# A change to a kernel

A Trainium2 kernel in raw Bass. Each change is traced through the code before it is run; then its result is given, and at the end why.

## The inputs

From the reference program:

~~~python
kernel_name = 'mk_xattn_seq_d1_seqx_r2_80a393'
~~~

The reference program's inputs, by name, type and shape:

~~~text
x: float32 [16, 512, 512]
ctx_1024: float32 [16, 512, 512]
L0_xattn_Wq: float32 [512, 512]
L0_xattn_bq: float32 [512]
L0_xattn_Wk: float32 [512, 512]
L0_xattn_bk: float32 [512]
L0_xattn_Wv: float32 [512, 512]
L0_xattn_bv: float32 [512]
L0_xattn_Wo: float32 [512, 512]
L0_xattn_bo: float32 [512]
L0_xattn_ln1_g: float32 [512]
L0_xattn_ln1_b: float32 [512]
L0_xattn_W1: float32 [512, 2048]
L0_xattn_b1: float32 [2048]
L0_xattn_W2: float32 [2048, 512]
L0_xattn_b2: float32 [512]
L0_xattn_ln2_g: float32 [512]
L0_xattn_ln2_b: float32 [512]
~~~

## The kernel

This version passes the check below. Parts that the changes do not touch are left out, as marked.

~~~python
import numpy as np
import concourse.bass as bass
from concourse import mybir
from contextlib import ExitStack
F32 = mybir.dt.float32
F32R = mybir.dt.float32r
BF16 = mybir.dt.bfloat16
U32 = mybir.dt.uint32
F16 = mybir.dt.float16
ALU = mybir.AluOpType
ACT = mybir.ActivationFunctionType
AX_X = mybir.AxisListType.X
P = 128
# ... lines 14 to 20 left out
class Item:
    def __init__(self, n, parity):
        self.n, self.parity = n, parity
def due(window, slot, slots, items, first, span=1):
    n, parity = window
    for back in range(BACK + 1):
        k = slot + slots * back - first
        if 0 <= k < span:
            at = n - back if back else n
            if not isinstance(at, int) or 0 <= at < items:
                yield Item(at, (parity - back) % 2), k
def after_first(steps):
    return [(item, k) for item, k in steps if not (isinstance(item.n, int) and item.n == 0)]
def wait_for(eng, sem, per, item, c):
    if isinstance(item.n, int):
        if per * item.n + c > 0:
            eng.wait_ge(sem, per * item.n + c)
    else:
        eng.wait_ge(sem, item.n * per + c if c else item.n * per)
def wait_for_all(eng, *waits):
    values = []
    for sem, per, item, c in waits:
        if isinstance(item.n, int):
            values.append(per * item.n + c)
        else:
            values.append(eng.snap(eng.to_reg(item.n * per + c)))
    for (sem, _, item, _), value in zip(waits, values):
        if not isinstance(item.n, int) or value > 0:
            eng.wait_ge(sem, value)
def run_windows(eng, items, emit, peeled=BACK):
    for w in range(peeled):
        emit((w, w % 2))
    with eng.Fori(0, (items - peeled) // 2) as pair:
        for parity in range(2):
            emit((pair * 2 + (peeled + parity), parity))
# ... lines 56 to 91 stand in the diff
    GROUPS = HEADS // 4
    HD = D // HEADS
    QT = S // P
    VW = 3 * HD + 2
    SLOTS = 12 * GROUPS
# ... lines 97 to 103 stand in the diff
    LIN = 32
    OUT = LIN + 4
    MAX_AT = LIN + 25
    ROW_AT = MAX_AT + 11
    ST_AT = ROW_AT + 6
    PV_AT = ST_AT + 3
    UNITS = [("v", 0), ("v", 1), ("k", 0), ("q", 0), ("v", 2), ("k", 1), ("q", 1), ("v", 3),
             ("k", 2), ("q", 2), ("k", 3), ("q", 3)]
# ... lines 112 to 120 stand in the diff
    ST_UNITS = [((0, 0),), ((1, 0), (3, 3 * P)), ((2, 0),)]
    ST_WIDTH = [4 * P, 4 * P, 2 * P]
    FIRST = [("v", None), ("c", None), ("k", LIN + 1), ("q", LIN + 5)]
    NCHUNK = 2 * KT
    CONSTS = 5 + 6 + 3 + 2
    RAW = KT
    PROBS = 4
    with ExitStack() as stack:
        def sb(name, shape, dt):
            return stack.enter_context(nc.sbuf_tensor(name, shape, dt))
        def sem(name):
            return stack.enter_context(nc.semaphore(name))
        with ExitStack() as place:
            place.enter_context(nc.sbuf_tensor("first_at", [P, 4, KT, S], F32))
            first = place.enter_context(nc.sbuf_tensor("first", [P, len(FIRST), KT, S], F32))
        acts = {"c": sb("ctxT", [P, 2, KT, S], F32R), "x": sb("xT", [P, 2, KT, S], F32R)}
        stage = sb("stage", [P, 2, 2, 2, S], F32R)
        probs = sb("probs", [P, PROBS, S], F32)
        prob_hi = sb("prob_hi", [P, 4, S], F16)
        prob_lo = sb("prob_lo", [P, 4, S], F16)
        W = {w: sb(f"w{w}", [P, 2, KT, D], F32R) for w in "vkq"}
        heads = sb("heads", [P, GROUPS, 2, 4, S], F32R)
        raw = sb("raw", [P, RAW, D], F32)
# ... lines 144 to 147 left out
        rows = sb("rows", [P, 2, 32], F32)
        osum = sb("osum", [P, QT, HD], F32)
        onorm = sb("onorm", [P, 2, QT, 4, HD], F32)
        bias = {"k": sb("bk", [P, GROUPS], F32), "q": sb("bq", [P, GROUPS], F32)}
# ... lines 152 to 156 left out
        lin_ps = stack.enter_context(nc.psum_tensor("lin_ps", [P, 2, 512], F32))
        max_ps = stack.enter_context(nc.psum_tensor("max_ps", [P, 2, 512], F32))
        st_ps = stack.enter_context(nc.psum_tensor("st_ps", [P, 2, 512], F32))
# ... lines 160 to 164 left out
        raw_loaded = [sem(f"raw_loaded{i}") for i in range(RAW)]
        hi_done = sem("hi_done")
        lo_done = sem("lo_done")
# ... lines 168 to 186 left out
        def chunk_of(kind, j):
            return {"c": 3 * KT, "x": 4 * KT}[kind] + j
# ... lines 189 to 193 left out
        block = stack.enter_context(nc.Block())
        @block.sync
        def _(sp):
            sources = {"v": weights["v"], "c": cT[0], "k": weights["k"], "q": weights["q"]}
            for g, (kind, _) in enumerate(FIRST):
# ... lines 199 to 204 left out
                if kind == "k":
                    sp.wait_ge(consts, 1)
                    sp.dma_start(ctx_rows.rearrange("(b s) d -> b s d", s=S)[:, 0, :],
# ... lines 208 to 213 stand in the diff
                return a[bass.ds(sp.snap(item.n), 1), j * P:(j + 1) * P, :].rearrange("a p s -> (a p) s")
            def emit(window):
                for s in range(SLOTS):
                    if isinstance(window[0], int) and (window[0], s) == (B + 1, EARLY):
                        sp.wait_ge(lin_step, SLOTS * B)
# ... lines 219 to 242 stand in the diff
                                         (st_done, SLOTS, item, 12 * t + 12 - SLOTS))
                            for part in range(3):
                                for i in range(4):
                                    four = stage[32 * i:32 * i + 32, t % 2, :, :, :].rearrange("p a b n -> p (a b) n")
                                    pick = (four[:, 0:3:2, :], four[:, 1:3, :], four[:, 0:4:3, :])[part]
# ... lines 248 to 256 stand in the diff
                            wait_for_all(sp, (lo_done, NCHUNK, item, chunk_of("c", j) + 1))
                            sp.dma_start(raw[:, j, :], src).then_inc(raw_loaded[j], 16)
                    for t in range(GROUPS):
                        for item, _ in due(window, s, SLOTS, B, PV_AT + 12 * t + 14):
                            f = t * P
                            if isinstance(item.n, int):
# ... lines 263 to 266 left out
                            src = onorm[:, t % 2, :, :, :].rearrange("p q h d -> p q (h d)")
                            wait_for_all(sp, (o_out, HEADS, item, 4 * t + 4))
                            sp.dma_start(dst[1:P, 0, :], src[1:P, 0, :]).then_inc(stored[t % 2], 16)
                            sp.dma_start(dst[:, 1:QT, :], src[:, 1:QT, :]).then_inc(stored[t % 2], 16)
                    for t in range(GROUPS):
                        for item, _ in due(window, s, SLOTS, B, ROW_AT + 12 * t):
                            wait_for_all(sp, (rows_ready, GROUPS, item, t + 1))
                            both = heads[96:98, t, 0, :, :].bitcast(F32).rearrange("p h (q a n) -> p (h q) a n",
                                                                                   a=P // 32, n=32)
# ... lines 276 to 285 stand in the diff
            zeros = vf[:, 0:P // 2].bitcast(BF16)
            pool.memset(onorm[0:B, 0, :, :, :].rearrange("p q h d -> p (q h d)"), 0.0).then_inc(consts, 1)
            pool.memset(vf[:, 0:P // 2], 0.0).then_inc(consts, 1)
# ... lines 289 to 308 left out
            def emit(window):
                for s in range(SLOTS):
                    for item, k in due(window, s, SLOTS, B, ST_AT, SLOTS):
# ... lines 312 to 314 left out
                        pool.tensor_tensor(prob_lo[:, k % 4, 0:w], probs[:, k % PROBS, 0:w],
                                           prob_hi[:, k % 4, 0:w], ALU.subtract).then_inc(pl_done, 1)
            run_windows(pool, B, emit)
# ... lines 318 to 324 stand in the diff
                act.activation(parts[:, 0, :], src, ACT.Copy).then_inc(hi_done, 1)
            for kind, at in FIRST:
                if at is None:
                    first_split(kind, split_first)
            act.wait_ge(const_loaded, 32)
            def emit(window):
                for s in range(SLOTS):
                    for kind, at in FIRST:
                        if isinstance(window[0], int) and (window[0], s) == (0, at):
                            first_split(kind, split_first)
                    for n, (kind, t) in enumerate(UNITS):
                        if kind == "v":
                            for item, _ in due(window, s, SLOTS, B, OUT + 4 * n):
                                wait_for(act, lin_step, SLOTS, item, 4 * n + 4)
                                wait_for(act, pv_done, SLOTS, item, 1 - SLOTS)
                                act.activation(V[:, item.parity, t, :, HD:2 * HD],
                                               lin_ps[:, n % 2, :].rearrange("p (h d) -> p h d", d=HD), ACT.Copy
                                               ).then_inc(v_hi, 1)
                            for item, _ in due(window, s, SLOTS, B, OUT + 4 * n + 1):
                                wait_for(act, lin_out, len(UNITS), item, n + 1)
                                act.activation(V[:, item.parity, t, :, 2 * HD:3 * HD],
# ... lines 346 to 353 left out
                    for j in range(KT):
                        for item, _ in after_first(due(window, s, SLOTS, B, CTX_SPLIT + 2 * j)):
# ... lines 356 to 372 left out
        def _(dve):
            def split(item, kind, j):
                wait_for(dve, hi_done, NCHUNK, item, chunk_of(kind, j) + 1)
                dve.tensor_tensor(acts[kind][:, 1, j, :], raw[:, j, :], acts[kind][:, 0, j, :], ALU.subtract
                                  ).then_inc(lo_done, 1)
            def split_first(n, src, parts):
                dve.wait_ge(hi_done, n + 1)
                dve.tensor_tensor(parts[:, 1, :], src, parts[:, 0, :], ALU.subtract).then_inc(lo_done, 1)
            for kind, at in FIRST:
# ... lines 382 to 401 stand in the diff
                dve.wait_ge(bounds.step, 3)
                dve.scalar_tensor_tensor(out=value[:, 3:4], in0=w1, scalar=evac[:, 0:1], in1=b1,
                                         op0=ALU.mult, op1=ALU.add).then_inc(bounds.step, 1)
# ... lines 405 to 419 left out
                dve.tensor_tensor(evac[:, 0:1], evac[:, 2:3], scale[:, 3:4], ALU.mult).then_inc(bounds.ready, 1)
            def emit(window):
                for s in range(SLOTS):
# ... lines 423 to 441 stand in the diff
                            wait_for(dve, max_read, NMAX * GROUPS, item, NMAX * (t + 1))
                            wait_for(dve, rows_ready, GROUPS, item, t)
                            by_head = maxima[:, t % 2, :, :].rearrange("p q h -> p h q")
# ... lines 445 to 447 left out
                            dve.scalar_tensor_tensor(out=lo.bitcast(F32R), in0=by_head, scalar=-1.0, in1=hi,
                                                     op0=ALU.mult, op1=ALU.subtract).then_inc(neg_step, 1)
                            wait_for(dve, neg_step, 2 * GROUPS, item, 2 * t + 2)
                            wait_for(dve, rows_loaded[t % 2], 128, item, 64 * (t // 2))
                            dve.transpose(rows[:, t % 2, :].bitcast(U32),
                                          negmax_parts[:, :, :, :].rearrange("p c h q -> p (c h q)").bitcast(U32)
                                          ).then_inc(rows_ready, 1)
                    for j in range(KT):
                        for item, _ in after_first(due(window, s, SLOTS, B, CTX_SPLIT + 2 * j + 2)):
# ... lines 457 to 459 left out
                    for n, (kind, t) in enumerate(UNITS):
                        if kind == "v":
                            vr = vf[:, :].rearrange("p (h d) -> p h d", d=HD)
                            for item, _ in due(window, s, SLOTS, B, OUT + 4 * n):
                                wait_for(dve, v_hi, QT, item, t + 1)
                                wait_for(dve, v_lo, QT, item, t)
                                dve.tensor_tensor(vr, lin_ps[:, n % 2, :].rearrange("p (h d) -> p h d", d=HD),
                                                  V[:, item.parity, t, :, HD:2 * HD], ALU.subtract
                                                  ).then_inc(lin_out, 1)
                            for item, _ in due(window, s, SLOTS, B, OUT + 4 * n + 2):
                                wait_for(dve, v_mid, QT, item, t + 1)
                                dve.tensor_tensor(V[:, item.parity, t, :, 0:HD], vr,
                                                  V[:, item.parity, t, :, 2 * HD:3 * HD], ALU.subtract
                                                  ).then_inc(v_lo, 1)
                        else:
                            qk = "qk".index(kind)
                            for item, _ in due(window, s, SLOTS, B, OUT + 4 * n):
                                wait_for(dve, kq_hi, len(KQ_INDEX), item, KQ_INDEX[kind, t] + 1)
                                dve.scalar_tensor_tensor(out=stage[:, t % 2, qk, 1, :], in0=lin_ps[:, n % 2, :],
                                                         scalar=bias[kind][:, t:t + 1], in1=stage[:, t % 2, qk, 0, :],
                                                         op0=ALU.add, op1=ALU.subtract).then_inc(lin_out, 1)
                    for t in range(GROUPS):
                        for item, k in due(window, s, SLOTS, B, MAX_AT + 12 * t, 12):
                            if k < NMAX:
                                q, hs = MAX_UNITS[k]
# ... lines 485 to 496 left out
                                for a, h in enumerate(hs):
                                    last = dve.tensor_tensor_reduce(
                                        out=scores[:, a, :], in0=scores[:, a, :], in1=mask_q[:, S - w:S], scale=1.0,
                                        scalar=MASKED, op0=ALU.add, op1=ALU.max, accum_out=maxima[:, t % 2, q, h:h + 1])
                                last.then_inc(max_read, 1)
                    for h in range(HEADS):
                        t, i = h // 4, h % 4
                        o = o_ps[:, h % 2, 0:QT * VW].rearrange("p (q w) -> p q w", w=VW)
                        for item, _ in due(window, s, SLOTS, B, PV_AT + 3 * h + 3):
                            wait_for(dve, pv_done, SLOTS, item, 3 * h + 3)
                            wait_for(dve, o_out, HEADS, item, h)
                            dve.tensor_reduce(osum[:, :, :],
                                              o[:, :, 0:3 * HD].rearrange("p q (c d) -> p q d c", c=3),
                                              AX_X, ALU.add).then_inc(o_step, 1)
# ... lines 511 to 522 left out
        def _(pe):
            pe.wait_ge(consts, CONSTS)
            def scores_for_max(item, t, k):
                q, hs = MAX_UNITS[k]
# ... lines 527 to 535 left out
                for a, i in enumerate(hs):
                    last = pe.matmul(max_ps[:, bank, a * w:(a + 1) * w], heads[0:96, t, 0, i, q * P:(q + 1) * P],
                                     heads[0:96, t, 1, i, 0:w], start=(q > 0 and a == 0), stop=(a == len(hs) - 1),
                                     skip_group_check=True)
                last.then_inc(max_done, 1)
            def linear(window, s):
                for n, (kind, t) in enumerate(UNITS):
                    a = acts["x" if kind == "q" else "c"]
                    for item, j in due(window, s, SLOTS, B, LIN + 4 * n, 4):
                        first = isinstance(item.n, int) and item.n == 0
                        if n == 0 and first:
                            pe.wait_ge(lo_done, KT + j + 1)
                        elif n in (0, UNITS.index(("q", 0))):
                            wait_for(pe, lo_done, NCHUNK, item, chunk_of("cx"[n > 0], j) + 1)
                        elif first and (kind, t) == ("k", 0) and j == 0:
                            pe.wait_ge(lo_done, 3 * KT)
                        if j == 0:
                            wait_for(pe, lin_out, len(UNITS), item, n - 1)
                        for m, (aw, aa) in enumerate(((0, 0), (0, 1), (1, 0))):
                            if kind == "v":
                                last = pe.matmul(lin_ps[:, n % 2, :], a[:, aw, j, t * P:(t + 1) * P],
                                                 W[kind][:, aa, j, :], start=(j == 0 and m == 0),
                                                 stop=(j == KT - 1 and m == 2))
                            else:
                                last = pe.matmul(lin_ps[:, n % 2, :], W[kind][:, aw, j, t * P:(t + 1) * P],
                                                 a[:, aa, j, :], start=(j == 0 and m == 0),
                                                 stop=(j == KT - 1 and m == 2))
                        last.then_inc(lin_step, 1)
# ... lines 564 to 568 left out
            def transposed_scores(window, s, opens):
                for item, k in due(window, s, SLOTS, B, ST_AT, SLOTS):
# ... lines 571 to 575 left out
                    for m, (kt, at) in enumerate(ST_UNITS[c]):
                        w = S - kt * P
                        last = pe.matmul(st_ps[:, k % 2, at:at + w], heads[0:98, t, 1, i, kt * P:(kt + 1) * P],
                                         heads[0:98, t, 0, i, kt * P:S], start=(opens and m == 0), stop=not opens,
                                         skip_group_check=True)
                    if not opens:
                        last.then_inc(st_done, 1)
            def values(window, s):
                for item, k in due(window, s, SLOTS, B, PV_AT, SLOTS):
# ... lines 585 to 590 left out
                    for m, (kt, at) in enumerate(ST_UNITS[c]):
                        for q in range(kt, QT):
# ... lines 593 to 597 left out
                            last = pe.matmul(o[:, HD:3 * HD + 1], prob_lo[:, k % 4, col:col + P],
                                             v[:, HD:3 * HD + 1], start=False, stop=(c == 2),
                                             skip_group_check=True)
                    last.then_inc(pv_done, 1)
            def masks(window, s, opens):
                for item, k in due(window, s, SLOTS, B, ST_AT, SLOTS):
# ... lines 604 to 607 left out
                    last = pe.matmul(tiles, identb[:, :], mask_k[:, 0:len(unit), :] if k % 3 else mask_k0[:, :, :],
                                     start=opens, stop=not opens, skip_group_check=True)
                    if not opens:
                        last.then_inc(st_done, 1)
# ... lines 612 to 629 left out
class Early:
    def __init__(self, nc, stack, d, ff):
        self.RAW, self.U, self.bytes = 4, 2, 0
        with ExitStack() as place:
            def sb(name, shape):
                self.bytes += 4 * int(np.prod(shape[1:]))
                return place.enter_context(nc.sbuf_tensor(name, shape, F32))
            self.raw = sb("raw2", [P, self.RAW, d])
            self.o_in = sb("o_in", [P, self.U, d])
            self.x_in = sb("x_in", [P, self.U, d])
            self.vec = {v: sb("vec_" + v, [P, d]) for v in FRONT_VECTORS + BACK_VECTORS}
            self.b1c = sb("b1c", [P, ff // P])
            self.bvc = sb("bvc", [P, d // P])
        self.stored = [stack.enter_context(nc.semaphore(f"stored{i}")) for i in range(2)]
        self.raw_loaded = [stack.enter_context(nc.semaphore(f"w_loaded{i}")) for i in range(self.RAW)]
        self.o_loaded = [stack.enter_context(nc.semaphore(f"o_loaded{u}")) for u in range(self.U)]
        self.x_loaded = stack.enter_context(nc.semaphore("x_loaded"))
        self.front_loaded = stack.enter_context(nc.semaphore("front_loaded"))
        self.back_loaded = stack.enter_context(nc.semaphore("back_loaded"))
    def load_blocks(self, sp, u, rows, loaded):
        for b in range(P // 32):
            src = rows.rearrange("(a t) (j b f) -> b t j a f", t=32, f=32, b=P // 32)[b]
            dst = self.o_in[32 * b:32 * b + 32, u, :].rearrange("t (j a f) -> t j a f", f=32, a=P // 32)
            sp.dma_start(dst, src).then_inc(loaded[u], 16)
# ... lines 654 to 657 left out
    def load(self, sp, ctx_rows, x, wo, b1, bv, vectors):
        T = self.U * P
        self.load_tokens(sp, ctx_rows[0:T, :], x[0:T, :])
        for n in range(self.RAW):
            sp.dma_start(self.raw[:, n, :], wo[n * P:(n + 1) * P, :]).then_inc(self.raw_loaded[n], 16)
        for names, loaded in ((FRONT_VECTORS, self.front_loaded), (BACK_VECTORS, self.back_loaded)):
            for v in names:
                sp.dma_start(self.vec[v][:, :], vectors[v].rearrange("(a n) -> a n", a=1).to_broadcast([P, x.shape[1]])
                             ).then_inc(loaded, 16)
        sp.dma_start(self.b1c[:, :], b1).then_inc(self.front_loaded, 16)
        sp.dma_start(self.bvc[:, :], bv).then_inc(self.front_loaded, 16)
def feed(nc, ctx_rows, all_stored, x, wo, w1, w2, early, out, bounds):
    N, D = x.shape
    FF = w1.shape[1]
    KT, FT = D // P, FF // P
    U = early.U
    T = U * P
    CHUNKS = N // T
    SLOTS = FT
    assert early.RAW == KT
    assert D == 512 and FT == 16 and N % T == 0 and CHUNKS % 2 == 0 and CHUNKS > BACK
    LOAD = 0
    ADD_BO = 2
    OTR = 2
    PROJ = 5
    RES = 7
# ... lines 684 to 695 stand in the diff
        def sem(name):
            return stack.enter_context(nc.semaphore(name))
        sb("early", [P, early.bytes], mybir.dt.uint8)
        raw, o_in, x_in, vec, b1c, bvc = early.raw, early.o_in, early.x_in, early.vec, early.b1c, early.bvc
        raw_loaded, o_loaded, x_loaded = early.raw_loaded, early.o_loaded, early.x_loaded
        front_loaded, back_loaded = early.front_loaded, early.back_loaded
        x1_rows = nc.dram_tensor("x1_rows", [T, D], F32, kind="Internal").ap()
        Wo = sb("Wo", [P, 2, KT, D], F32R)
        W1 = sb("W1", [P, 2, KT, FF], F16)
        W2 = sb("W2", [P, 2, FT, D], F16)
        turned = sb("turned", [P, 2, 2, KT, T], F32R)
        x1_halves = sb("x1_halves", [P, 2, 2, KT, T], F16)
# ... lines 708 to 715 stand in the diff
        mv = sb("mv", [P, 2, U, 2], F32)
        gate = sb("gate", [P, 2, 1], F32)
        sd = sb("sd", [P, 2, U], F32)
        ve = sb("ve", [P, 2, U], F32)
        rs = sb("rs", [P, 2, 3, U], F32)
        acc = stack.enter_context(nc.psum_tensor("acc", [P, 2, U, 512], F32))
        h_ps = stack.enter_context(nc.psum_tensor("h_ps", [P, 2, 512], F32))
        front = stack.enter_context(nc.psum_tensor("front", [P, 2, 512], F32))
# ... lines 724 to 748 left out
        h_lo = sem("h_lo")
        ffn_done = sem("ffn_done")
# ... lines 751 to 777 left out
        def _(sp):
# ... lines 779 to 784 left out
            def emit(window):
                for s in range(SLOTS):
# ... lines 787 to 798 left out
                    for n in weights_due(window, s):
                        if n + RAW < len(chunks):
                            sp.wait_ge(w_lo, n + 1)
                            sp.dma_start(raw[:, n % RAW, :], chunks[n + RAW][0]).then_inc(raw_loaded[n % RAW], 16)
# ... lines 803 to 827 left out
        def _(act):
# ... lines 829 to 831 left out
            def emit(window):
                for s in range(SLOTS):
                    for kind, at in ((0, OTR), (1, X1_TURN)):
                        for u in range(U):
                            for item, _ in due(window, s, SLOTS, CHUNKS, at + (1 + 2 * u, u)[kind]):
                                n = U * kind + u
                                both = turned[:, item.parity, :, :, u * P:(u + 1) * P]
                                if kind:
                                    wait_for(act, x1_turned, U, item, u + 1)
                                    wait_for(act, h_done, FT, item, -FT)
                                    act.activation(x1_halves[:, item.parity, 0, :, u * P:(u + 1) * P],
# ... lines 843 to 845 left out
                                else:
                                    wait_for(act, ctx_turned, U, item, u + 1)
                                    wait_for(act, proj_done, U, item, -U)
                                    if isinstance(item.n, int) and item.n == 1:
                                        act.wait_ge(bv_done, 1)
                                act.activation(both[:, 0, :, :], block_turned[:, :, :], ACT.Copy).then_inc(turned_hi, 1)
                    if isinstance(window[0], int) and (window[0], s) == (0, OTR + 1):
                        act.wait_ge(front_loaded, 16 * (len(FRONT_VECTORS) + 2))
                        act.activation(bv_parts[:, 0, :, :], bvc[:, :].unsqueeze(2).to_broadcast([P, KT, P]), ACT.Copy
                                       ).then_inc(bv_hi, 1)
                    for n in weights_due(window, s):
                        act.wait_ge(raw_loaded[n % RAW], 16 * (n // RAW + 1))
                        if n < KT:
                            act.activation(chunks[n][1][:, 0, :], raw[:, n % RAW, :], ACT.Copy).then_inc(w_hi, 1)
                        else:
                            act.activation(chunks[n][1][:, 0, :], raw[:, n % RAW, :], ACT.Copy, scale=weight_scale[n]
# ... lines 862 to 864 left out
                    for item, _ in due(window, s, SLOTS, CHUNKS, RES2 + 1):
                        root(1, item)
                    for item, f in due(window, s, SLOTS, CHUNKS, FFN1, FT):
# ... lines 868 to 878 stand in the diff
        @block.vector
        def _(dve):
            def statistics(norm, item, u, tile):
                dve.bn_stats(stats[:, norm, u, :], tile).then_inc(ln_step[norm], 1)
            def variance(norm, item, tiles):
# ... lines 884 to 889 left out
                for u, tile in enumerate(tiles):
                    dve.scalar_tensor_tensor(out=tile, in0=tile, scalar=mv[:, norm, u, 0:1],
                                             in1=vec[f"g{norm + 1}"][:, :], op0=ALU.subtract, op1=ALU.mult
                                             ).then_inc(ln_scaled[norm], 1)
            def normalise(norm, item, tiles):
# ... lines 895 to 906 left out
                for u, tile in enumerate(tiles):
# ... lines 908 to 916 left out
            def emit(window):
                for s in range(SLOTS):
# ... lines 919 to 934 left out
                    for kind, at in ((0, OTR), (1, X1_TURN)):
                        for u in range(U):
                            for item, _ in due(window, s, SLOTS, CHUNKS, at + (1 + 2 * u, u)[kind]):
                                n = U * kind + u
                                wait_for(dve, turned_hi, 2 * U, item, n + 1)
                                if kind:
                                    both = x1_halves[:, item.parity, :, :, u * P:(u + 1) * P]
                                    dve.scalar_tensor_tensor(out=both[:, 1, :, :], in0=block_turned[:, :, :],
                                                             scalar=scale_x1, in1=both[:, 0, :, :], op0=ALU.mult,
                                                             op1=ALU.subtract).then_inc(turned_lo, 1)
# ... lines 945 to 948 left out
                    if isinstance(window[0], int) and (window[0], s) == (0, OTR + 1):
                        dve.wait_ge(bv_hi, 1)
                        dve.tensor_tensor(bv_parts[:, 1, :, :], bvc[:, :].unsqueeze(2).to_broadcast([P, KT, P]),
                                          bv_parts[:, 0, :, :], ALU.subtract).then_inc(bv_lo, 1)
                    for n in weights_due(window, s):
# ... lines 954 to 958 left out
                        else:
                            dve.scalar_tensor_tensor(out=dst[:, 1, :], in0=raw[:, n % RAW, :], scalar=weight_scale[n],
                                                     in1=dst[:, 0, :], op0=ALU.mult, op1=ALU.subtract
                                                     ).then_inc(w_lo, 1)
                    for u in range(U):
                        for item, _ in due(window, s, SLOTS, CHUNKS, RES + 2 * u):
# ... lines 965 to 967 left out
                            tile = x1[:, item.parity, u, :]
# ... lines 969 to 971 left out
                            if u == U - 1:
                                variance(0, item, [x1[:, item.parity, v, :] for v in range(U)])
                    for item, _ in due(window, s, SLOTS, CHUNKS, NORM1):
                        normalise(0, item, [x1[:, item.parity, u, :] for u in range(U)])
                    for item, _ in due(window, s, SLOTS, CHUNKS, RES2):
                        if isinstance(item.n, int) and item.n == 0:
                            dve.wait_ge(back_loaded, 16 * len(BACK_VECTORS))
                        for u in range(U):
                            wait_for(dve, ffn_done, FT, item, FT)
                            wait_for(dve, b2_added, U, item, u + 1)
                            wait_for(dve, y_stored, 16, item, 0)
                            dve.scalar_tensor_tensor(out=y[:, u, :], in0=acc[:, item.parity, u, :], scalar=y_evac,
                                                     in1=x1[:, item.parity, u, :], op0=ALU.mult, op1=ALU.add
# ... lines 985 to 987 left out
                        variance(1, item, [y[:, u, :] for u in range(U)])
                    for item, _ in due(window, s, SLOTS, CHUNKS, RES2 + 1):
# ... lines 990 to 996 stand in the diff
        def _(pe):
            def emit(window):
                for s in range(SLOTS):
                    if isinstance(window[0], int) and (window[0], s) == (0, BV_AT):
                        pe.wait_ge(bv_lo, 1)
                        pe.wait_ge(w_lo, KT)
                        for j in range(KT):
                            for m, (aa, aw) in enumerate(((0, 0), (0, 1), (1, 0))):
                                last = pe.matmul(front[:, 1, :], bv_parts[:, aa, j, :], Wo[:, aw, j, :],
                                                 start=(j == 0 and m == 0), stop=(j == KT - 1 and m == 2))
                        last.then_inc(bv_done, 1)
                    for u in range(U):
                        for item, half in due(window, s, SLOTS, CHUNKS, PROJ + 2 * u, 2):
                            if half == 0:
                                wait_for(pe, turned_lo, 2 * U, item, u + 1)
                                wait_for(pe, res_done, U, item, u + 1 - U)
                                if u == 1 and isinstance(item.n, int) and item.n == 0:
                                    pe.wait_ge(bo_step, 3)
                                if isinstance(item.n, int) and item.n == 0:
                                    pe.wait_ge(w_lo, KT)
                            for j in range(half * KT // 2, (half + 1) * KT // 2):
                                for m, (aa, aw) in enumerate(((0, 0), (0, 1), (1, 0))):
                                    last = pe.matmul(front[:, u, :], turned[:, item.parity, aa, j, u * P:(u + 1) * P],
                                                     Wo[:, aw, j, :], start=(j == 0 and m == 0),
                                                     stop=(j == KT - 1 and m == 2))
                            if half:
                                last.then_inc(proj_done, 1)
                    for item, f in due(window, s, SLOTS, CHUNKS, FFN1, FT):
                        if f == 0:
                            wait_for(pe, turned_lo, 2 * U, item, 2 * U)
                        if isinstance(item.n, int) and item.n == 0:
                            pe.wait_ge(w_lo, w1_chunks(f))
                        wait_for(pe, h_out, FT, item, f + 1 - 2)
                        for j in range(KT):
                            for m, (aw, aa) in enumerate(((0, 0), (0, 1), (1, 0))):
                                last = pe.matmul(h_ps[:, f % 2, 0:T], W1[:, aw, j, f * P:(f + 1) * P],
                                                 x1_halves[:, item.parity, aa, j, :], start=(j == 0 and m == 0),
                                                 stop=(j == KT - 1 and m == 2))
                        last.then_inc(h_done, 1)
                    for item, f in due(window, s, SLOTS, CHUNKS, FFN2, FT):
                        if f == 0:
                            wait_for(pe, y_done, U, item, -U)
                        if isinstance(item.n, int) and item.n == 0:
                            pe.wait_ge(w_lo, w2_chunks(f))
# ... lines 1041 to 1059 stand in the diff
                               lambda sp: early.load(sp, ctx_rows, a["x"], a["Wo"], a["b1"], a["bv"], vectors),
                               bounds)
        feed(nc, ctx_rows, all_stored, a["x"], a["Wo"], a["W1"], a["W2"], early, out, bounds)
def kernel(**inputs):
# ... lines 1064 to 1067 left out
    def columns(v):
        return v.reshape(-1, P).T
    x, ctx = given("x"), given("ctx_1024")
    b, s, d = x.shape
    w = {n: given("L0_xattn_" + n) for n in ("Wq", "Wk", "Wv", "Wo", "W1", "W2", "bq", "bk", "bv", "bo", "b1", "b2",
# ... lines 1073 to 1079 stand in the diff
    for name in INPUTS:
        arrays["in_" + name] = np.ascontiguousarray(layout[name])
        args[name] = nc.dram_tensor("in_" + name, arrays["in_" + name].shape, F32, kind="ExternalInput").ap()
    out = nc.dram_tensor("out", [b * s, d], F32, kind="ExternalOutput").ap()
# ... lines 1084 to 1086 left out
~~~

## The check

Each version is built for the chip and then run in the instruction-level simulator with its race detector on. The run must end, and the outputs must be finite and agree with the reference within bounds. A version can fail by a data race, a semaphore race, a deadlock, NaN or inf, wrong values, a read of memory that it has not written, or a refusal by the build. The simulator fills memory that was never written with NaN and refuses most reads of bytes that still belong to an earlier tile.

## Change 1, to the kernel above

~~~diff
--- before.py
+++ after.py
@@ -56,36 +56,34 @@
     for w in range(items, items + BACK):
         emit((w, w % 2))
 class Bounds:
-    def __init__(self, nc, stack, w1, w2, b1, g1, be1, d):
+    def __init__(self, nc, stack, w1, w2, b1, g1, be1):
         def sb(name, shape, dt=F32):
             return stack.enter_context(nc.sbuf_tensor(name, shape, dt))
         def sem(name):
             return stack.enter_context(nc.semaphore(name))
-        self.chunk = sb("scan_chunk", [P, 512])
-        self.part = sb("scan_part", [P, 1])
+        self.large = [w1.rearrange("r (c n) -> (r c) n", n=512), w2.rearrange("r (c n) -> (r c) n", n=512)]
+        b1_cols, norm_cols = b1.shape[1], g1.shape[0] // P
+        self.small_at = [(b1, slice(0, b1_cols))]
+        for n, v in enumerate((g1, be1)):
+            at = b1_cols + n * norm_cols
+            self.small_at.append((v.rearrange("(p n) -> p n", p=P), slice(at, at + norm_cols)))
+        self.b1_part, self.norm_part = slice(0, b1_cols), slice(b1_cols, b1_cols + 2 * norm_cols)
+        self.small = sb("scan_small", [P, b1_cols + 2 * norm_cols])
+        self.part = sb("scan_part", [P, 2])
         self.top = sb("scan_top", [P, 4])
         self.value = sb("scale_value", [P, 4])
         self.power = sb("scale_power", [P, 4])
         self.scale = sb("scale", [P, 4])
         self.evac = sb("scale_evac", [P, 4])
-        self.rows = nc.dram_tensor("scan_rows", [2, P], F32, kind="Internal").ap()
+        self.rows = nc.dram_tensor("scan_rows", [P, 4], F32, kind="Internal").ap()
         self.cleared = sem("scan_cleared")
-        self.loaded = sem("scan_loaded")
+        self.small_loaded = sem("scan_small_loaded")
         self.seen = sem("scan_seen")
         self.kept = sem("scan_kept")
         self.spread = sem("scan_spread")
+        self.gathered = sem("scan_gathered")
         self.step = sem("scale_step")
         self.ready = sem("scales_ready")
-        self.small = [(v[n * 512:(n + 1) * 512].rearrange("(a n) -> a n", a=1).to_broadcast([P, 512]), column)
-                      for v, column in ((b1, 2), (g1, 3), (be1, 3)) for n in range(v.shape[0] // 512)]
-        self.large = [w1.rearrange("r (c n) -> (r c) n", n=512), w2.rearrange("r (c n) -> (r c) n", n=512)]
-    def load(self, sp, src):
-        sp.dma_start(self.chunk[:, :], src).then_inc(self.loaded, 16)
-    def look(self, dve):
-        return dve.tensor_reduce(self.part[:, :], self.chunk[:, :], AX_X, ALU.max, apply_absolute_value=True)
-    def keep(self, dve, column):
-        top = self.top[:, column:column + 1]
-        return dve.tensor_tensor(top, top, self.part[:, :], ALU.max)
 def attention(nc, xT, cT, weights, biases, ctx_rows, stored, load_early, bounds):
     B, D, S = xT.shape
     KT = D // P
@@ -97,7 +95,7 @@
     SCALE = float(HD) ** -0.5
     PROB_BIAS = PROB_BITS * float(np.log(2.0))
     assert D == S == 512 and HD == 32 and B % 2 == 0 and B > BACK
-    CTX_LOAD = 0
+    CTX_LOAD = 8
     CTX_SPLIT = 24
     X_LOAD = 28
     X_SPLIT = 37
@@ -112,9 +110,9 @@
     KQ_INDEX = {u: n for n, u in enumerate(u for u in UNITS if u[0] != "v")}
     GROUP_READY = {t: OUT + 4 * UNITS.index(("q", t)) + 1 for t in range(GROUPS)}
     EARLY = ROW_AT + 12 * (GROUPS - 1) + 1 - 2 * SLOTS
-    SCAN = [(14, 20), (38, 44)]
-    SCANS = len(SCAN)
-    SMALL = len(bounds.small)
+    SCAN_LOAD = 44
+    SCAN_LOOK = SLOTS + 6
+    SCANS = len(bounds.large)
     MAX_UNITS = [(0, (0, 1, 2, 3)), (1, (0, 1)), (1, (2, 3)), (2, (0,)), (2, (1,)), (2, (2,)), (2, (3,)),
                  (3, (0,)), (3, (1,)), (3, (2,)), (3, (3,))]
     NMAX = len(MAX_UNITS)
@@ -208,6 +206,8 @@
                                  onorm[0:B, 0, :, :, :].rearrange("p q h d -> p (q h d)")).then_inc(first_rows, 16)
                     for i in range(KT):
                         sp.dma_start(raw[:, i, :], xT[0, i * P:(i + 1) * P, :]).then_inc(raw_loaded[i], 16)
+            for src, at in bounds.small_at:
+                sp.dma_start(bounds.small[:, at], src).then_inc(bounds.small_loaded, 16)
             def source(a, item, j):
                 if isinstance(item.n, int):
                     return a[item.n, j * P:(j + 1) * P, :]
@@ -219,24 +219,21 @@
                         for i in range(2):
                             sp.wait_ge(stored[i], 32 * GROUPS // 2)
                         load_early(sp)
-                    for n, (at, _) in enumerate(SCAN):
-                        for item, _ in due(window, s, SLOTS, B, at):
+                    for item, _ in due(window, s, SLOTS, B, SCAN_LOAD):
+                        for n in range(SCANS):
                             whole = bounds.large[n]
                             if isinstance(item.n, int):
                                 src = whole[item.n * P:(item.n + 1) * P, :]
                             else:
                                 src = whole[bass.ds(sp.snap(item.n * P), P), :]
-                            wait_for_all(sp, (bounds.seen, SCANS, item, SMALL + n))
-                            bounds.load(sp, src)
-                    if isinstance(window[0], int) and (window[0], s) == (B, 2):
-                        sp.wait_ge(bounds.kept, SMALL + SCANS * B)
-                        for n in range(SCANS):
-                            sp.dma_start(bounds.rows[n:n + 1, :].rearrange("a p -> p a"), bounds.top[:, n:n + 1]
-                                         ).then_inc(bounds.spread, 16)
-                        sp.wait_ge(bounds.spread, 16 * SCANS)
-                        sp.dma_start(bounds.chunk[:, 0:SCANS * P],
-                                     bounds.rows.rearrange("a p -> (a p)").rearrange("(a n) -> a n", a=1)
-                                     .to_broadcast([P, SCANS * P])).then_inc(bounds.loaded, 16)
+                            wait_for_all(sp, (lo_done, NCHUNK, item, chunk_of("x", n) + 1))
+                            sp.dma_start(raw[:, n, :], src).then_inc(raw_loaded[n], 16)
+                    if isinstance(window[0], int) and (window[0], s) == (B, SCAN_LOOK - SLOTS + 2):
+                        sp.wait_ge(bounds.kept, B)
+                        sp.dma_start(bounds.rows, bounds.top[:, :]).then_inc(bounds.spread, 16)
+                        sp.wait_ge(bounds.spread, 16)
+                        sp.dma_start(raw[:, 0, :], bounds.rows.rearrange("p c -> (p c)").rearrange("(a n) -> a n", a=1)
+                                     .to_broadcast([P, 4 * P])).then_inc(bounds.gathered, 16)
                     for t in range(GROUPS):
                         for item, _ in due(window, s, SLOTS, B, GROUP_READY[t]):
                             wait_for_all(sp, (lin_out, len(UNITS), item, UNITS.index(("q", t)) + 1),
@@ -248,9 +245,10 @@
                                     sp.dma_start(heads[32 * part:32 * part + 32, t, :, i, :].bitcast(F32),
                                                  pick.bitcast(F32)).then_inc(heads_loaded[t], 16)
                     for j in range(KT):
-                        for item, _ in after_first(due(window, s, SLOTS, B, CTX_LOAD + 2 * j)):
+                        for item, _ in after_first(due(window, s, SLOTS, B, CTX_LOAD + j)):
                             src = source(cT, item, j)
-                            wait_for_all(sp, (lo_done, NCHUNK, item, chunk_of("x", j) + 1 - NCHUNK))
+                            scanned = [(bounds.seen, SCANS, item, 2)] if j < SCANS else []
+                            wait_for_all(sp, (lo_done, NCHUNK, item, chunk_of("x", j) + 1 - NCHUNK), *scanned)
                             sp.dma_start(raw[:, j, :], src).then_inc(raw_loaded[j], 16)
                         for item, _ in after_first(due(window, s, SLOTS, B, X_LOAD + 2 * j)):
                             src = source(xT, item, j)
@@ -276,10 +274,6 @@
                             for a in range(P // 32):
                                 sp.dma_start(both[:, :, a, :], rows[32 * a:32 * a + 32, t % 2, :]
                                              ).then_inc(rows_loaded[t % 2], 16)
-            for n, (src, _) in enumerate(bounds.small):
-                if n:
-                    sp.wait_ge(bounds.seen, n)
-                bounds.load(sp, src)
             run_windows(sp, B, emit)
         @block.gpsimd
         def _(pool):
@@ -318,7 +312,7 @@
         @block.scalar
         def _(act):
             def split(item, kind, j):
-                wait_for(act, raw_loaded[j], 32, item, 16 if kind == "x" else 0)
+                wait_for(act, raw_loaded[j], 48 if j < SCANS else 32, item, 16 if kind == "x" else 0)
                 act.activation(acts[kind][:, 0, j, :], raw[:, j, :], ACT.Copy).then_inc(hi_done, 1)
             def split_first(n, src, parts):
                 act.wait_ge(first_loaded[n], 16)
@@ -382,20 +376,11 @@
                 if at is None:
                     first_split(kind, split_first)
             dve.wait_ge(const_loaded, 32)
-            dve.memset(bounds.top[:, :], 0.0).then_inc(bounds.cleared, 1)
-            for n, (_, column) in enumerate(bounds.small):
-                dve.wait_ge(bounds.loaded, 16 * (n + 1))
-                if n:
-                    dve.wait_ge(bounds.kept, n)
-                else:
-                    dve.wait_ge(bounds.cleared, 1)
-                bounds.look(dve).then_inc(bounds.seen, 1)
-                dve.wait_ge(bounds.seen, n + 1)
-                bounds.keep(dve, column).then_inc(bounds.kept, 1)
+            dve.memset(bounds.top[:, 0:SCANS], 0.0).then_inc(bounds.cleared, 1)
             def scales(dve):
                 w1, w2, b1, norm = (bounds.top[:, n:n + 1] for n in range(4))
                 value, power, scale, evac = bounds.value, bounds.power, bounds.scale, bounds.evac
-                dve.wait_ge(bounds.kept, SMALL + SCANS * B + 1)
+                dve.wait_ge(bounds.kept, B + 1)
                 dve.tensor_scalar(value[:, 0:2], bounds.top[:, 0:2], 1e-12, None, ALU.max).then_inc(bounds.step, 1)
                 dve.tensor_scalar(value[:, 2:3], norm, NORM_BOUND, 1e-12, ALU.mult, ALU.max).then_inc(bounds.step, 1)
                 dve.tensor_scalar(evac[:, 0:1], norm, 2.0 * D, None, ALU.mult).then_inc(bounds.step, 1)
@@ -423,19 +408,26 @@
                     for kind, at in FIRST:
                         if isinstance(window[0], int) and (window[0], s) == (0, at):
                             first_split(kind, split_first)
-                    for n, (_, at) in enumerate(SCAN):
-                        for item, _ in due(window, s, SLOTS, B, at):
-                            wait_for(dve, bounds.loaded, 16 * SCANS, item, 16 * (SMALL + n + 1))
-                            wait_for(dve, bounds.kept, SCANS, item, SMALL + n)
-                            bounds.look(dve).then_inc(bounds.seen, 1)
-                            wait_for(dve, bounds.seen, SCANS, item, SMALL + n + 1)
-                            bounds.keep(dve, n).then_inc(bounds.kept, 1)
-                    if isinstance(window[0], int) and (window[0], s) == (B, 12):
-                        dve.wait_ge(bounds.loaded, 16 * (SMALL + SCANS * B + 1))
-                        dve.tensor_reduce(bounds.top[:, 0:SCANS],
-                                          bounds.chunk[:, 0:SCANS * P].rearrange("p (a n) -> p a n", n=P), AX_X, ALU.max
+                    if isinstance(window[0], int) and (window[0], s) == (0, SLOTS - 1):
+                        dve.wait_ge(bounds.small_loaded, 16 * len(bounds.small_at))
+                        for column, at in ((2, bounds.b1_part), (3, bounds.norm_part)):
+                            dve.tensor_reduce(bounds.top[:, column:column + 1], bounds.small[:, at], AX_X, ALU.max,
+                                              apply_absolute_value=True).then_inc(bounds.seen, 1)
+                    for item, _ in due(window, s, SLOTS, B, SCAN_LOOK):
+                        for n in range(SCANS):
+                            wait_for(dve, raw_loaded[n], 48, item, 32)
+                        wait_for(dve, bounds.kept, 1, item, 0)
+                        dve.tensor_reduce(bounds.part[:, :], raw[:, 0:SCANS, :], AX_X, ALU.max,
+                                          apply_absolute_value=True).then_inc(bounds.seen, SCANS)
+                        wait_for(dve, bounds.seen, SCANS, item, SCANS + 2)
+                        if isinstance(item.n, int) and item.n == 0:
+                            dve.wait_ge(bounds.cleared, 1)
+                        top = bounds.top[:, 0:SCANS]
+                        dve.tensor_tensor(top, top, bounds.part[:, :], ALU.max).then_inc(bounds.kept, 1)
+                    if isinstance(window[0], int) and (window[0], s) == (B, SCAN_LOOK - SLOTS + 10):
+                        dve.wait_ge(bounds.gathered, 16)
+                        dve.tensor_reduce(bounds.top[:, :], raw[:, 0, :].rearrange("p (r c) -> p c r", c=4), AX_X, ALU.max
                                           ).then_inc(bounds.kept, 1)
-                    if isinstance(window[0], int) and (window[0], s) == (B, 14):
                         scales(dve)
                     for t in range(GROUPS):
                         for item, _ in due(window, s, SLOTS, B, ROW_AT + 12 * t):
@@ -684,12 +676,14 @@
     NORM1 = 10
     X1_TURN = 14
     FFN1 = 16
-    FFN2 = FFN1 + 2
+    FFN2 = FFN1 + 4
     RES2 = FFN2 + FT
     STORE = RES2 + 4
     W1Q = FF // 512
     RAW = early.RAW
     PEELED = 4
+    HS = 8
+    HF = 4
     with ExitStack() as stack:
         def sb(name, shape, dt):
             return stack.enter_context(nc.sbuf_tensor(name, shape, dt))
@@ -708,8 +702,8 @@
         b1s = sb("b1s", [P, FT], F32)
         block_turned = sb("block_turned", [P, KT, P], F32)
         x1 = sb("x1", [P, 2, U, D], F32)
-        hf = sb("hf", [P, 2, T], F32)
-        hs = sb("hs", [P, 4, 2, T], F16)
+        hf = sb("hf", [P, HF, T], F32)
+        hs = sb("hs", [P, HS, 2, T], F16)
         y = sb("y", [P, U, D], F32)
         bo_row0 = sb("bo_row0", [P, D], F32)
         stats = sb("stats", [P, 2, U, 6], F32)
@@ -868,11 +862,11 @@
                         if isinstance(item.n, int) and item.n == 0 and f == 0:
                             act.wait_ge(b1_scaled, 1)
                         wait_for(act, h_done, FT, item, f + 1)
-                        wait_for(act, h_lo, FT, item, f + 1 - 2)
-                        wait_for(act, ffn_done, FT, item, f + 1 - 4)
-                        act.activation(hf[:, f % 2, :], h_ps[:, f % 2, 0:T], ACT.Relu,
+                        wait_for(act, h_lo, FT, item, f + 1 - HF)
+                        wait_for(act, ffn_done, FT, item, f + 1 - HS)
+                        act.activation(hf[:, f % HF, :], h_ps[:, f % 2, 0:T], ACT.Relu,
                                        bias=b1s[:, f:f + 1], scale=h_evac)
-                        act.activation(hs[:, f % 4, 0, :], h_ps[:, f % 2, 0:T], ACT.Relu,
+                        act.activation(hs[:, f % HS, 0, :], h_ps[:, f % 2, 0:T], ACT.Relu,
                                        bias=b1s[:, f:f + 1], scale=h_evac).then_inc(h_out, 1)
             act.wait_ge(bounds.ready, 1)
             run_windows(act, CHUNKS, emit, PEELED)
@@ -990,7 +984,7 @@
                         normalise(1, item, [y[:, u, :] for u in range(U)])
                     for item, f in due(window, s, SLOTS, CHUNKS, FFN1, FT):
                         wait_for(dve, h_out, FT, item, f + 1)
-                        dve.tensor_tensor(hs[:, f % 4, 1, :], hf[:, f % 2, :], hs[:, f % 4, 0, :], ALU.subtract
+                        dve.tensor_tensor(hs[:, f % HS, 1, :], hf[:, f % HF, :], hs[:, f % HS, 0, :], ALU.subtract
                                           ).then_inc(h_lo, 1)
             run_windows(dve, CHUNKS, emit, PEELED)
         @block.tensor
@@ -1041,19 +1035,19 @@
                         wait_for(pe, h_lo, FT, item, f + 1)
                         for u in range(U):
                             for m, (aa, aw) in enumerate(((0, 0), (0, 1), (1, 0))):
-                                last = pe.matmul(acc[:, item.parity, u, :], hs[:, f % 4, aa, u * P:(u + 1) * P],
+                                last = pe.matmul(acc[:, item.parity, u, :], hs[:, f % HS, aa, u * P:(u + 1) * P],
                                                  W2[:, aw, f, :], start=(f == 0 and m == 0),
                                                  stop=(f == FT - 1 and m == 2))
                         last.then_inc(ffn_done, 1)
             run_windows(pe, CHUNKS, emit, PEELED)
-INPUTS = ["xT", "cT", "x", "Wq", "Wk", "Wv", "Wo", "W1", "W2", "bq", "bk", "bv", "b1", "b1_row",
+INPUTS = ["xT", "cT", "x", "Wq", "Wk", "Wv", "Wo", "W1", "W2", "bq", "bk", "bv", "b1",
           "bo", "g1", "be1", "b2", "g2", "be2"]
 def build(nc, a, out):
     tokens, d = a["x"].shape
     ctx_rows = nc.dram_tensor("ctx_rows", [tokens, d], F32, kind="Internal").ap()
     vectors = {v: a[v] for v in FRONT_VECTORS + BACK_VECTORS}
     with ExitStack() as stack:
-        bounds = Bounds(nc, stack, a["W1"], a["W2"], a["b1_row"], a["g1"], a["be1"], d)
+        bounds = Bounds(nc, stack, a["W1"], a["W2"], a["b1"], a["g1"], a["be1"])
         early = Early(nc, stack, d, a["W1"].shape[1])
         all_stored = attention(nc, a["xT"], a["cT"], {w: a["W" + w] for w in "vkq"}, {w: a["b" + w] for w in "kq"},
                                ctx_rows, early.stored,
@@ -1073,7 +1067,7 @@
                                              "ln1_g", "ln1_b", "ln2_g", "ln2_b")}
     layout = {"xT": x.transpose(0, 2, 1), "cT": ctx.transpose(0, 2, 1), "x": x.reshape(b * s, d),
               "Wq": w["Wq"], "Wk": w["Wk"], "Wv": w["Wv"], "Wo": w["Wo"], "W1": w["W1"], "W2": w["W2"],
-              "bq": columns(w["bq"]), "bk": columns(w["bk"]), "bv": columns(w["bv"]), "b1": columns(w["b1"]), "b1_row": w["b1"],
+              "bq": columns(w["bq"]), "bk": columns(w["bk"]), "bv": columns(w["bv"]), "b1": columns(w["b1"]),
               "bo": w["bo"], "g1": w["ln1_g"], "be1": w["ln1_b"], "b2": w["b2"], "g2": w["ln2_g"], "be2": w["ln2_b"]}
     nc = bacc.Bacc("TRN2", target_bir_lowering=False, num_devices=1, dynamic_dma_scratch_size=2048)
     arrays, args = {}, {}
~~~

### Trace

1. The diff, in order.
 - `Bounds`: `chunk` [P,512] goes. `small` [P, b1_cols + 2·norm_cols], `part` [P,2], DRAM `rows` [P,4], and semaphores `small_loaded` and `gathered` come in.
 - `CTX_LOAD` 0 to 8; `SCAN_LOAD` 44; `SCAN_LOOK` = SLOTS+6.
 - Sync queue: small loads; W1/W2 scan loads into `raw[:, 0]` and `raw[:, 1]`; a gather through `rows` into `raw[:, 0, :]`; an extra wait on context loads.
 - Scalar `split`: 48 per item for j<2.
 - Vector: clear of two columns, small reductions, one two-column look per item, final reduction.
 - Feed: `FFN2` lag 2 to 4, `hf` 2 to 4 slots, `hs` 4 to 8 slots.
 - Inputs: `b1_row` dropped, `b1` passed to `Bounds`.

2. Constants. D=512, HD=32, so HEADS=16, GROUPS=4, SLOTS=48, KT=4, NCHUNK=8. `SCAN_LOOK`=54, which is slot 6 of the next window. The value of `BACK` is left out, but `PV_AT + 12*t + 14` reaches 77+50=127, so at least two windows back are served.

3. Small loads. `b1` is `columns(...)`, [128,16], and fills columns 0:16. `g1` and `be1` as `"(p n) -> p n"` are [128,4] each, filling 16:20 and 20:24, so all 24 columns are written. Three DMAs give 48, and `small_loaded, 16 * len(bounds.small_at)` waits for 48. The full count proves landing. The parts read, 0:16 and 16:24, match columns 2 and 3 of `top`.

4. Who writes each column of `top` before use? `memset(bounds.top[:, 0:SCANS])` covers 0 and 1; the reductions at (0,47) write 2 and 3. These are disjoint. The first keep waits `cleared` 1 and `seen` 4, the latter including both small reductions. It falls in window 1, slot 6, an integer window if at least two are peeled, as the two-window lag requires. All four columns are therefore defined before the transfer to `rows`.

5. Counts on `raw_loaded[0]`. Item 0: x gives 16, scan gives 32. Item 1: context 48, x 64, scan 80. `split` waits 48·0+16=16 for x0, 48 for c1 and 64 for x1. The look waits `48, item, 32`: 32, then 80. Middle item 7: c 336, x 352, scan 368, and the look asks 336+32=368. Last item 15 (B = 16): scan 768, look 720+32=752. The last pair disagrees. Recounting: after item n the total is 16·(3n+2), because item 0 has no context load through `raw`; n=15 gives 752. The 768 was a slip and the counts agree. For j=2,3 the old 32 per item still fits two loads.

6. Can loads in flight on one semaphore fill each other's count? The scan load waits `lo_done` for `chunk_of("x", n) + 1`, and that split followed a full `raw_loaded` wait. The context load for item n+1 waits `seen` 2(n+1)+2, reached only by look n: 2 small plus 2(n+1). That look waited for the scan's count. The x load lies behind the context split in the same slot of `raw`. One DMA per semaphore is outstanding, so the warning about shared DMA semaphores in the Trainium skill's page on DMA does not apply. The same waits close write-after-read on `raw[:, 0:2, :]`.

7. `part` and the keep. Look n waits `kept` ≥ n, so keep n-1 has read `part`. Keep n waits `seen` ≥ 2n+4, reached exactly by look n, so it does not read a stale result on its own engine. The `kept` wait at look n orders the read-modify-write of `top` too.

8. `.then_inc(bounds.seen, SCANS)` adds 2 from a Vector instruction. Is that legal? The Trainium skill's overview lists compute semaphores as incremented by 1, and does not say how the build treats a 2. No printed line settles it. Arithmetically every wait after the small pair falls on an even target, so the addition gives the right totals. This remains a refusal risk.

9. Circular waits in attention. Sync at slot 44 needs x splits 0 and 1, whose `X_SPLIT` is 37; the exact spacing of their Vector half is left out, but the context pair uses `+ 2*j + 2`, which on the same pattern gives at most 41. Vector slot 6 of the next window needs the slot-44 loads. Sync slot 8 needs that look. Context splits begin at 24, after loads at 8 to 11. At window B, slot 6 gives `kept` 16, sync slot 8 waits 16, and Vector slot 16 waits `gathered`. Each dependency goes forward in slots.

10. The gather. `rows` [128,4] is fully written, with `spread` 16 waited before it is read. The flattened source is 512 elements broadcast to [128,512], equal to `raw[:, 0, :]`. The last reader, look 15, is behind `kept` B, and context loads for item B do not exist. `"p (r c) -> p c r", c=4` picks element r·4+c and reduces 128 rows to [P,4]. Absolute maxima are nonnegative, so a plain max is right, and b1 and norm now also become maxima over all partitions. The overwrite of `top` follows the DMA that read it, through `spread` then `gathered`. `scales` waits `kept` B+1=17, given by this reduction.

11. Does the early load overlap this? `Early` places about 28 KiB from the point where attention starts: 8+4+4 KiB plus 2 KiB vectors. The first buffers there are `ctxT` and `xT`, 32 KiB together, so `raw` lies beyond. The load is in window B+1, guarded by `lin_step`. `Bounds` shrinks by about 2 KiB and shifts both bases alike.

12. Feed buffers. T=256. Scalar before `hf[:, f % 4]` waits `h_lo` ≥ 16n+f-3, so f-4 has been consumed. Before `hs[:, f % 8, 0]` it waits `ffn_done` ≥ 16n+f-7, so f-8 has been read by TensorE. For item 1, f=0: `h_lo` 13 and `ffn_done` 9. FT=16 is divisible by 4 and 8, so slots continue across items. Vector writes part 1 after `h_out`, which inherits that wait. All six indices in producer and consumers use `HF`/`HS`; none printed keeps the old modulus.

13. Feed schedule. FFN2 runs slots 20..35, RES2 is 36, STORE 40, still two windows back. FFN2 f at slot 20+f needs `h_lo` from 16+f. Item 1 f at 32+f needs `ffn_done` f+9, produced at slot 28+f. `acc` parity is reused at 52, after RES2. `x1[parity]` is rewritten by RES of item n+2 at 39, after RES2 at 36. For item 0, TensorE asks for W2 chunks later than before. The b2 addition and store lines are left out; they are keyed by item semaphores in what is printed.

14. Space. Feed gains 2 KiB for `hf` and 4 KiB for `hs` and loses about 2 KiB in `Bounds`; printed tensors total near 164 KiB, with room below the partition limit. Attention shrinks.

15. Weighing. No race, stuck wait or miscount is found. The riskiest new access is the scan data sharing `raw[:, 0:2, :]` with x and context tiles; it is closed by the `chunk_of("x", n) + 1` wait before and `scanned = [(bounds.seen, SCANS, item, 2)]` after. Residual risks are the increment by 2 and the unseen feed lines. The forecast is a pass.

Verdict before the run: it passes the check (chance of passing: 86 in 100).

### Result

The version passed the check. It also gave the right result on a Trainium2 chip.

## Why change 1 passed

A near version failed with a data race:

~~~text
RaceCondition: Single-core race (core 0)
WRITE(raw) without proper synchronization with prior op READ(raw) which is DVE instruction #31, but this WRITE is only synchronized with DVE instructions through #29. The current op is SDMA packets on HWDGE queue of SP (qSPDynamicHW) engines 0,1,2,3,4,5,6,7,8,9,10,11,12,13,14,15 (#40 on engine 0).
Prior Instruction I-3350 : DVE TensorReduce out=[dt.float32@scan_part_set:[[2, 128], [1, 2]]] in=[dt.float32@raw_set:[[2048, 128], [512, 2], [1, 512]]] op=AluOpType.max axis=AxisListType.X apply_absolute_value=True  update:S[scan_seen]+=2
[cut]
~~~

From that version to this one:

~~~diff
--- before.py
+++ after.py
@@ -248,7 +248,6 @@
                         for item, _ in after_first(due(window, s, SLOTS, B, CTX_LOAD + j)):
                             src = source(cT, item, j)
-                            wait_for_all(sp, (lo_done, NCHUNK, item, chunk_of("x", j) + 1 - NCHUNK))
-                            if j < SCANS:
-                                pass
+                            scanned = [(bounds.seen, SCANS, item, 2)] if j < SCANS else []
+                            wait_for_all(sp, (lo_done, NCHUNK, item, chunk_of("x", j) + 1 - NCHUNK), *scanned)
                             sp.dma_start(raw[:, j, :], src).then_inc(raw_loaded[j], 16)
                         for item, _ in after_first(due(window, s, SLOTS, B, X_LOAD + 2 * j)):
@@ -414,5 +413,5 @@
                         for column, at in ((2, bounds.b1_part), (3, bounds.norm_part)):
                             dve.tensor_reduce(bounds.top[:, column:column + 1], bounds.small[:, at], AX_X, ALU.max,
-                                              apply_absolute_value=True).then_inc(bounds.cleared, 1)
+                                              apply_absolute_value=True).then_inc(bounds.seen, 1)
                     for item, _ in due(window, s, SLOTS, B, SCAN_LOOK):
                         for n in range(SCANS):
@@ -421,7 +420,7 @@
                         dve.tensor_reduce(bounds.part[:, :], raw[:, 0:SCANS, :], AX_X, ALU.max,
                                           apply_absolute_value=True).then_inc(bounds.seen, SCANS)
-                        wait_for(dve, bounds.seen, SCANS, item, SCANS)
+                        wait_for(dve, bounds.seen, SCANS, item, SCANS + 2)
                         if isinstance(item.n, int) and item.n == 0:
-                            dve.wait_ge(bounds.cleared, 3)
+                            dve.wait_ge(bounds.cleared, 1)
                         top = bounds.top[:, 0:SCANS]
                         dve.tensor_tensor(top, top, bounds.part[:, :], ALU.max).then_inc(bounds.kept, 1)
~~~

The easiest place to break is `raw[:, 0:2, :]`. A scan tile is loaded over the finished x tile, the Vector `tensor_reduce` reads it, and the next item's context load overwrites it.

The load's older wait, `chunk_of("x", j) + 1 - NCHUNK` on `lo_done`, proves only that the x split is done. That split comes before the scan load, so it says nothing about the look.

The added `scanned = [(bounds.seen, SCANS, item, 2)] if j < SCANS else []` covers the look. Before loading item n+1, sync needs `seen` at 2(n+1)+2 = 2n+4. The two small reductions give 2 and looks 0 to n give 2(n+1), so look n must have completed.

The near version had `pass` there. Its message names the read, the `TensorReduce` over `raw` that updates `S[scan_seen]+=2`, as Vector #31, while the SP write was synchronized only through #29. The writer is likely the context load for j<2, since the message gives no source for it. The small reductions then incremented `cleared`; moving them to `seen` makes the offset 2 correct.

The rule comes from the message and the code: a DMA that overwrites a tile last read by another engine needs a wait that implies the last reader's completion. The version also gave the right result on the chip.

The trace in hindsight. The forecast was right. Step 6 decided it: it names the `seen` wait and counts 2 small increments plus 2 per look; steps 7 and 15 agree.

Step 5 says "scan 768" but corrects itself to 752 = 16·(3·15+2). Step 14's "printed tensors total near 164 KiB" is false: the large printed ones add up to about 160 KiB, counting `early` at 28.

The result settles step 8's doubt: a Vector increment of 2 builds and runs. Step 9 inferred the x split's slots from the context pattern, steps 11 and 14 the number of vectors, and step 13 left the b2 addition and store unseen; the pass shows no fault there.

To carry over. When a staging buffer gains another load and reader per item, check that the next overwrite has a wait that implies that new reader's completion, and recount its offset including one-off increments such as the two small reductions.
